# A change to a kernel

A Trainium2 kernel in raw Bass. Each change is traced through the code before it is run; then its result is given, and at the end why.

## The inputs

The reference program's inputs, by name, type and shape:

~~~text
x: float32 [64, 2048, 24, 12]
L0_conv_pe_w: float32 [2048, 768]
L0_conv_pe_b: float32 [768]
L0_conv_ln_g: float32 [768]
L0_conv_ln_b: float32 [768]
L0_conv_in_w: float32 [768, 3072]
L0_conv_conv_w: float32 [1536, 1, 3]
L0_conv_conv_b: float32 [1536]
L0_conv_A_log: float32 [1536, 16]
L0_conv_xproj_w: float32 [1536, 80]
L0_conv_dtproj_w: float32 [48, 1536]
L0_conv_dtproj_b: float32 [1536]
L0_conv_D_param: float32 [1536]
L0_conv_out_w: float32 [1536, 2048]
L1_conv_pe_w: float32 [2048, 768]
L1_conv_pe_b: float32 [768]
L1_conv_ln_g: float32 [768]
L1_conv_ln_b: float32 [768]
L1_conv_in_w: float32 [768, 3072]
L1_conv_conv_w: float32 [1536, 1, 3]
L1_conv_conv_b: float32 [1536]
L1_conv_A_log: float32 [1536, 16]
L1_conv_xproj_w: float32 [1536, 80]
L1_conv_dtproj_w: float32 [48, 1536]
L1_conv_dtproj_b: float32 [1536]
L1_conv_D_param: float32 [1536]
L1_conv_out_w: float32 [1536, 2048]
L2_conv_pe_w: float32 [2048, 768]
L2_conv_pe_b: float32 [768]
L2_conv_ln_g: float32 [768]
L2_conv_ln_b: float32 [768]
L2_conv_in_w: float32 [768, 3072]
L2_conv_conv_w: float32 [1536, 1, 3]
L2_conv_conv_b: float32 [1536]
L2_conv_A_log: float32 [1536, 16]
L2_conv_xproj_w: float32 [1536, 80]
L2_conv_dtproj_w: float32 [48, 1536]
L2_conv_dtproj_b: float32 [1536]
L2_conv_D_param: float32 [1536]
L2_conv_out_w: float32 [1536, 2048]
L3_conv_pe_W: float32 [2048, 768]
L3_conv_pe_b: float32 [768]
L3_conv_ln_g: float32 [768]
L3_conv_ln_b: float32 [768]
L3_conv_in_W: float32 [768, 3072]
L3_conv_conv_w: float32 [1536, 1, 3]
L3_conv_conv_b: float32 [1536]
L3_conv_xproj_W: float32 [1536, 80]
L3_conv_dt_W: float32 [48, 1536]
L3_conv_dt_b: float32 [1536]
L3_conv_A_log: float32 [1536, 16]
L3_conv_D_param: float32 [1536]
L3_conv_out_W: float32 [1536, 2048]
~~~

## The kernel

This version passes the check below. Parts that the changes do not touch are left out, as marked.

~~~python
from contextlib import ExitStack
import numpy as np
import concourse.bass as bass
from concourse import mybir
ALU = mybir.AluOpType
ACT = mybir.ActivationFunctionType
AX = mybir.AxisListType
F32 = mybir.dt.float32
P = 128
LAYERS = 4
B, C, H, W = 64, 2048, 24, 12
PIX = H * W
G3 = 3
T = G3 * G3
HID, INNER, STATE, RANK = 768, 1536, 16, 48
EPS = 1e-5
GN_GROUPS = 32
CJ = C // P
KH = HID // P
KI = INNER // P
DBC = RANK + 2 * STATE
HALVES = 2
HB = B // HALVES
TOK = HB * T
QB = 4
QG = B // QB
HG = HB // QB
CHUNKS = 4
JC = CJ // CHUNKS
CHUNK = JC * TOK
# ... lines 31 to 37 stand in the diff
WT = 12
XW = KI // 3
PEW = KH * CJ // WT
NZ = 4
MT = 4
XB = QB
FREE = 1
V_PEB, V_G, V_B = 0, KH, 2 * KH
V_CW = 3 * KH
V_CB = V_CW + 3 * KI
V_DTB = V_CB + KI
V_D = V_DTB + KI
V_A = V_D + KI
NV = V_A + KI * STATE
C_ID, C_BLK, C_ONE = 0, P, 2 * P
C_RS, C_PS, C_LE, C_EN, C_IE = (3 * P + T * n for n in range(5))
NC = 3 * P + 5 * T
def interpolation(n_out):
    src = np.clip((np.arange(n_out) + 0.5) * (G3 / n_out) - 0.5, 0.0, G3 - 1.0)
# ... lines 57 to 65 left out
def constants():
# ... lines 67 to 71 left out
    py = np.kron(np.eye(G3), np.ones((1, H // G3))) / (H // G3)
    px = np.kron(np.eye(G3), np.ones((1, W // G3))) / (W // G3)
    ly = np.array([(py @ ry @ u[k]) @ u[k] / n1[k] for k in range(G3)])
    lx = np.array([(px @ rx @ u[k]) @ u[k] / n1[k] for k in range(G3)])
    e = np.sqrt(np.outer(gy, gx)).ravel()
    lam = np.outer(ly, lx).ravel()
    n = np.outer(n1, n1).ravel()
    con = np.zeros((P, NC), np.float32)
    con[:, C_ID:C_ID + P] = np.eye(P)
    lanes = P // GN_GROUPS
    con[:, C_BLK:C_BLK + P] = np.kron(np.eye(GN_GROUPS), np.ones((lanes, lanes)))
    con[:, C_ONE:C_ONE + P] = 1.0 / HID
    en = 0.5 * e / n
    con[:, C_RS:C_RS + T] = 1 / (e * en)
    con[:, C_PS:C_PS + T] = e / (lam * n * (PIX // T)) / en
    con[:, C_LE:C_LE + T] = lam / e * en
    con[:, C_EN:C_EN + T] = en ** 2
    con[:, C_IE:C_IE + T] = en / e
    rmat = np.kron(ry, rx).T
    spread = np.zeros((P, PIX), np.float32)
    for i in range(QB):
        spread[32 * i:32 * i + T] = rmat
# ... lines 94 to 100 stand in the diff
STATE_STEP = [BACK_STEP[c * JC + JC - 1] + COPY_LAG for c in range(CHUNKS)]
CHUNK_STEP = [n + 2 for n in STATE_STEP]
SUM_STEP = [n + 1 for n in CHUNK_STEP]
GN_STEP = SUM_STEP[-1] + 1
VEC_STEP = GN_STEP
PE_STEP = [GN_STEP + n for n in (2, 3, 4, 6, 7, 8)]
LN_STEP = PE_STEP[-1] + 1
# ... lines 108 to 118 stand in the diff
    def __init__(self, back, here, front):
        self.steps = []
        for n in range(STEPS):
            todo = []
            if here:
                todo += [("z", m) for m in on(n, Z_STEP)]
            if back:
                todo += [("out", j) for j in on(n, BACK_STEP)]
            if here:
                todo += [("dt", m) for m in on(n, DT_STEP) if m >= MT]
            if front:
                todo += [("pe", m) for m in on(n, PE_STEP)]
                todo += [("in", i) for i in on(n, IN_STEP)]
                todo += [("xp", i) for i in range(KI // XW) if n == XP_STEP]
                todo += [("dt", m) for m in on(n, DT_STEP) if m < MT]
            self.steps.append(todo)
        every = [e for todo in self.steps for e in todo]
        self.product = {e: i for i, e in enumerate(e for e in every if e[0] != "xp")}
        self.chunks, self.at = [], []
        for n, todo in enumerate(self.steps):
            for kind, i in todo:
# ... lines 140 to 143 left out
                elif kind in ("out", "xp"):
                    self.chunks.append((kind, i, (kind, i)))
                    self.at.append(n)
                elif kind in ("in", "z") and i % 2 == 0:
                    self.chunks.append((kind, i, (kind, i + 1)))
                    self.at.append(n)
        assert not front or [e[0] for e in self.chunks[-WR:]] == ["xp"] * WR
        self.chunk = {(kind, i): n for n, (kind, i, _) in enumerate(self.chunks)}
# ... lines 152 to 154 left out
assert ROUND[0] % MB == 0 and ROUND[1] % WR == 0
class Order:
    def __init__(self, eng, sem):
        self.eng, self.sem, self.base, self.k = eng, sem, 0, 0
    def done(self, ins):
        ins.then_inc(self.sem, 1)
        self.k += 1
    def wait(self):
        self.eng.wait_ge(self.sem, self.base + self.k)
    def link(self, ins):
        self.done(ins)
        self.wait()
    def loop(self, start, end, per):
        return _OrderLoop(self, start, end, per)
class _OrderLoop:
# ... lines 170 to 178 left out
    def __exit__(self, *e):
        o = self.o
        if e[0] is None:
            assert o.k == self.per, (o.k, self.per)
        self.fori.__exit__(*e)
        o.base, o.k = self.base, self.k + (self.end - self.start) * self.per
def functionals(dve, o, S, M, ct, out, tmp, freed=None):
    a0, a1, a2, d0, d1, d2, m01, m23, a01, aw, dw, mdiff, msum = tmp
    for g, (a, d) in enumerate(((a0, d0), (a1, d1), (a2, d2))):
# ... lines 188 to 192 left out
    ins = dve.tensor_tensor(a01, a0, a1, ALU.add)
# ... lines 194 to 197 left out
    o.done(dve.scalar_tensor_tensor(aw, a1, 0.25, a0, ALU.mult, ALU.add))
    o.done(dve.tensor_tensor(out[3], d0, d1, ALU.add))
    o.done(dve.scalar_tensor_tensor(dw, d1, 0.75, d0, ALU.mult, ALU.add))
# ... lines 201 to 206 left out
    o.done(dve.scalar_tensor_tensor(out[4], a2, -2.0, a01, ALU.mult, ALU.add))
    o.done(dve.scalar_tensor_tensor(a0, a2, -1.25, aw, ALU.mult, ALU.add))
    o.done(dve.scalar_tensor_tensor(d0, d2, 0.25, dw, ALU.mult, ALU.add))
    o.wait()
    o.done(dve.scalar_tensor_tensor(out[2], mdiff, 3 * ct, a0, ALU.mult, ALU.add))
    o.done(dve.scalar_tensor_tensor(out[1], msum, -ct, d0, ALU.mult, ALU.add))
    o.wait()
FUNCTIONALS = 20
def to_points(dve, o, src, dst):
    o.done(dve.tensor_tensor(dst(0), src(0), src(2), ALU.add))
    o.done(dve.scalar_tensor_tensor(dst(1), src(2), -2.0, src(0), ALU.mult, ALU.add))
    o.wait()
    o.link(dve.tensor_tensor(dst(2), dst(0), src(1), ALU.subtract))
    o.link(dve.tensor_tensor(dst(0), dst(0), src(1), ALU.add))
def to_modes(dve, o, src, dst, ready=None):
# ... lines 222 to 224 left out
    o.link(dve.scalar_tensor_tensor(dst(2), src(1), -2.0, dst(0), ALU.mult, ALU.add))
# ... lines 226 to 228 left out
    else:
        o.link(last)
# ... lines 231 to 236 left out
def statistics(nc, sb, ps, sem, x, con_d, pr_d, s_d, cperp):
# ... lines 238 to 273 left out
    with nc.Block() as block:
# ... lines 275 to 318 left out
        def _(act):
# ... lines 320 to 322 left out
            def images(g, k):
                for i in range(QB):
                    act.wait_ge(x_full[i], (g + 1) * 16)
                    for n in range(2):
                        act.wait_ge(x_squared, FREE + (g * QB + i) * 2 + n)
                        act.activation(junk[:, 0:half], xb[:, i, n * half:(n + 1) * half], ACT.Square,
                                       accum_out=sumsq[:, bass.ds(g * QB + i, 1), n:n + 1]).then_inc(x_squared, 1)
                    act.wait_ge(x_squared, FREE + (g * QB + i + 1) * 2)
                    if i == 0:
                        act.wait_ge(ysum_free, FREE + g)
                    act.wait_ge(x_summed, g * QB + i + 1)
                    act.activation(ysum[:, k, i, :].rearrange("p (c n) -> p c n", c=CHUNKS), sums[:, i % 2, :, 0:JC * 6 * W],
                                   ACT.Copy).then_inc(ysum_full, 1)
            scales = energy_scales()
            def square(g):
                act.wait_ge(staged, g + 1)
                for k, scale in enumerate(scales):
                    ins = act.activation(sq_r[:].rearrange("p (j b k) -> p j b k", b=QB, k=T)[:, :, :, k], stage[:, 0, :, :, k],
                                         ACT.Square, scale=scale)
                ins.then_inc(r_squared, 1)
            images(0, 0)
            with act.Fori(0, QG // 2 - 1) as n:
                for k in range(2):
                    images(n * 2 + k + 1, 1 - k)
                    square(n * 2 + k)
            images(QG - 1, 1)
# ... lines 349 to 351 left out
        def _(dve):
# ... lines 353 to 355 left out
            def image(g, i):
# ... lines 357 to 363 left out
                o.done(dve.scalar_tensor_tensor(ymom[:, i, :], row_b[:, 0, :], 3.0, row_b[:, 1, :], ALU.mult, ALU.add))
# ... lines 365 to 372 left out
            def group(g, k, following):
# ... lines 374 to 389 left out
                st = stage[:].rearrange("p a j b (y x) -> p a b j y x", x=G3)
# ... lines 391 to 394 left out
                for kx in range(G3):
                    fx = (0, 3, 4)[kx]
                    dve.tensor_tensor(st[:, 0, :, :, :, kx], z[:, kx, :, :, 0:3], spread(rs[:, :, kx], 3), ALU.mult)
                    dve.tensor_tensor(st[:, 1, :, :, 0, kx], z[:, fx, :, :, 0],
                                      pscale[:, 0:1, kx].unsqueeze(1).broadcast_to([P, QB, CJ]), ALU.mult)
                    ins = dve.tensor_tensor(st[:, 1, :, :, 1:3, kx], z[:, fx, :, :, 3:5],
                                            spread(pscale[:, 1:3, kx], 2), ALU.mult)
# ... lines 402 to 404 left out
                        image(g + 1, i)
                dve.wait_ge(r_squared, g + 1)
                o.done(dve.tensor_reduce(esum[:], sq_r[:].rearrange("p (j b k) -> p b j k", b=QB, k=T), AX.XY, ALU.add))
                dve.wait_ge(x_squared, FREE + (g + 1) * QB * 2)
                sv2 = sumsq[:, bass.ds(g * QB, QB), :]
                o.link(dve.tensor_tensor(etot[:], sv2[:, :, 0], sv2[:, :, 1], ALU.add))
                dve.tensor_tensor(cperp[:, bass.ds(g * QB, QB)], etot[:], esum[:], ALU.subtract)
            for i in range(QB):
                image(0, i)
            with o.loop(0, QG // 2 - 1, 2 * per) as n:
                for k in range(2):
                    group(n * 2 + k, k, True)
            group(QG - 2, 0, True)
            group(QG - 1, 1, False)
def layers(nc, sb, ps, sem, con_d, vec_d, pe_d, in_d, xp_d, dt_d, out_d, pr_d, s_d, bc_d, cperp):
    con = sb("con", [P, NC], F32)
    vec = sb("vec", [P, 2, NV], F32)
    half_cw = sb("half_cw", [P, 4 * KI], F32)
    neg_a = sb("neg_a", [P, 2, KI * STATE], F32)
# ... lines 424 to 443 stand in the diff
    tok2 = xr[:, RING:RING + 2, :].rearrange("p k n -> p (k n)")[:, 0:KH * TOK]
    mm_ps = ps("mm_ps", [P, MB, 512], F32)
    ln_ps = ps("ln_ps", [P, 512], F32)
    gm_ps = ln_ps[:, 512 - HB:512]
    work_ps = ps("work_ps", [P, 3 * 512], F32)
    drive_ps = work_ps[:, 0:NS * TOK]
    wt_ps = work_ps[:, NS * TOK:(NS + 1) * TOK]
    ge_ps = ln_ps[:, 0:TOK]
    xp_ps = ln_ps
    con_full = sem("con_full")
    vec_full = sem("vec_full")
    w_full = [sem(f"w_full{i}") for i in range(WR)]
    pr_full = [sem(f"pr_full{i}") for i in range(2)]
    s_full = [sem(f"s_full{i}") for i in range(2)]
    s_stored = [sem(f"s_stored{i}") for i in range(2)]
    pr_added = [sem(f"pr_added{i}") for i in range(2)]
    bc_stored = sem("bc_stored")
    b_full = [sem(f"b_full{q}") for q in range(NQ)]
    c_full = [sem(f"c_full{q}") for q in range(NQ)]
    mm_done = sem("mm_done")
    mm_free = [sem(f"mm_free{i}") for i in range(MB)]
    r_sq = sem("r_sq")
    ge_done = sem("ge_done")
    gn_var, gn_std = sem("gn_var"), sem("gn_std")
    pn_ready = sem("pn_ready")
    tok_points, tok_biased = sem("tok_points"), sem("tok_biased")
    ln_sum, ln_std = sem("ln_sum"), sem("ln_std")
    tok_centred, tok_sq, tok_normed = sem("tok_centred"), sem("tok_sq"), sem("tok_normed")
    h_ready = sem("h_ready")
    xs_mid, conv_tanh, u_ready = sem("xs_mid"), sem("conv_tanh"), sem("u_ready")
    z_tanh = sem("z_tanh")
    xp_done, dbc_ready = sem("xp_done"), sem("dbc_ready")
    dtw_full = sem("dtw_full")
# ... lines 477 to 483 stand in the diff
    yhat_ready = sem("yhat_ready")
    cgrp_sum, cgrp_read = sem("cgrp_sum"), sem("cgrp_read")
    sp_steps = sem("sp_steps")
    own_d, own_a = sem("dve_own"), sem("act_own")
    ident = con[:, C_ID:C_ID + P]
    LAST = LAYERS * HALVES - 1
    GROUPS = KI // MT
    def totals(h, m):
        return odd[:] if m % 2 else xy[:, h, KI * TOK:KI * TOK + NS * TOK]
    def p_and_r(h, c):
        return xr[:, h * CHUNKS + c:RING + c % 2 + 1:RING + c % 2 - h * CHUNKS - c, :]
# ... lines 495 to 501 stand in the diff
        def __init__(self, plan, s, l, h, before, rounds, back, here, front, ago=None):
            self.plan, self.s, self.l, self.h = plan, s, l, h
            self.products, self.chunks, self.turns = before[0], before[1], rounds * (ROUND[1] // WR)
            self.rounds, self.uses = rounds * ROUND[0], rounds * (ROUND[0] // MB)
            self.back, self.here, self.front, self.ago = back, here, front, ago
        def made(self, *e):
            return self.rounds + self.products + self.plan.product[e] + 1
        def bank(self, *e):
            n = self.products + self.plan.product[e]
            return n % MB, self.uses + n // MB
        def used(self, *e):
            n = self.products + self.plan.product[e]
            return [self.uses + (n + MB - k) // MB for k in range(MB)]
        def weights(self, *e):
            n = self.chunks + self.plan.chunk[e]
            return n % WR, self.turns + n // WR + 1
    def each_slot(run, loop):
        def after(*plans):
            return sum(len(p.product) for p in plans), sum(len(p.chunks) for p in plans)
# ... lines 521 to 532 left out
    with nc.Block() as block:
        @block.sync
        def _(sp):
# ... lines 536 to 543 left out
            def load_s(h, c):
                sp.dma_start(lds[:, c % 2, :], s_d[h, c]).then_inc(s_full[c % 2], 16)
            def store_s(t, h, c):
# ... lines 547 to 549 left out
                sp.dma_start(s_d[h, c], lds[:, c % 2, :]).then_inc(s_stored[c % 2], 16)
            def load_pr(t, s, h, c):
                if c < 2 and t.here is not None:
                    after(h_ready, s * KH)
                if c < 2 and t.back is not None:
                    after(scanned, t.s * STEPS)
# ... lines 556 to 587 left out
            def spread(s, h):
# ... lines 589 to 594 left out
                for q in range(NQ + 1):
                    if q < NQ:
                        if again:
                            after(driven, s * STEPS - NQ + q + 1)
                        states(slice(q * NS, (q + 1) * NS), b_full[q])
                    if q > 0:
                        if again:
                            after(weighted, s * STEPS - NQ + q)
                        states(slice(STATE + (q - 1) * NS, STATE + q * NS), c_full[q - 1])
            def run(t):
# ... lines 605 to 611 left out
                for n, (kind, i, _) in enumerate(plan.chunks):
                    if n == VEC_CHUNK and plan is MIDDLE:
                        load_vec(t, s, h)
                    if n == 2 and t.here is not None:
# ... lines 616 to 619 left out
                    if n == 2 and t.here is not None and t.front is not None:
# ... lines 621 to 624 left out
                    if (kind, i) == ("xp", 0):
                        if t.here is not None:
# ... lines 627 to 630 left out
                    elif plan is ENDING:
                        after(*finished(t.ago, t.ago.plan.chunks[n - WR][2]))
                    elif plan is not FIRST:
                        after(xp_done, KI // XW * t.s + n + 1)
                    w_d, l, c = {"out": (out_d, t.back, i), "pe": (pe_d, t.front, i), "in": (in_d, t.front, i // 2),
                                 "xp": (xp_d, t.front, i), "z": (in_d, t.here, KI // 2 + i // 2)}[kind]
                    src = row(w_d, l, c)
                    k = (t.chunks + n) % WR
                    sp.dma_start(wring[:, k, 0:src.shape[1]], src).then_inc(w_full[k], 16)
                state_upto(t, s, h, STEPS, done)
            each_slot(run, sp.Fori)
        @block.gpsimd
        def _(pool):
            half = NS // 2 * TOK
            def weigh(s, h, n):
                m, q = n // NQ, n % NQ
                v = st[:, n % NST, :].rearrange("p (n t) -> p n t", t=TOK)
                to = v if q else totals(h, m).rearrange("p (n t) -> p n t", t=TOK)
                if m == 0:
                    pool.wait_ge(c_full[q], (s + 1) * 16)
                pool.wait_ge(scanned, s * STEPS + n + 1)
                pool.tensor_tensor(to, v, bc[:, STATE + q * NS:STATE + (q + 1) * NS, :], ALU.mult).then_inc(weighted, 1)
            def add(s, h, n):
                pool.wait_ge(weighted, s * STEPS + n + 1)
                to, q = totals(h, n // NQ), n % NQ
                if n >= STEPS - NQ:
                    if q > 1:
# ... lines 658 to 671 stand in the diff
                pool.wait_ge(y_halved, s * KI + m + 1)
                pool.tensor_tensor(yacc[:, 0:TOK], yacc[:, 0:TOK], yacc[:, TOK:2 * TOK], ALU.add).then_inc(y_summed, 1)
                pool.wait_ge(y_summed, s * KI + m + 1)
                pool.wait_ge(skips, s * KI + m + 1)
                pool.tensor_tensor(u, u, yacc[:, 0:TOK], ALU.add).then_inc(y_skipped, 1)
                k, uses = t.bank("z", m)
                pool.wait_ge(mm_free[k], FREE + uses + 1)
                pool.wait_ge(y_skipped, s * KI + m + 1)
                pool.tensor_tensor(u, u, zs[:, m % NZ, :], ALU.mult).then_inc(gated, 1)
            def add_state(t, h, c):
                for j in range(c * JC, (c + 1) * JC):
                    k, n = t.bank("out", j)
                    pool.wait_ge(mm_free[k], FREE + n + 1)
                pool.wait_ge(pr_full[c % 2], ((t.s + 1) * (CHUNKS // 2) + c // 2 + 1) * 32)
                pool.sem_inc(pool_steps, 1)
                pool.dma_start(p_and_r(h, c), twice(lds[:, c % 2, :]), accum_op=ALU.add).then_inc(pr_added[c % 2], 16)
            def run(t):
# ... lines 689 to 698 stand in the diff
                if t.here is not None:
                    add(t.s, t.h, STEPS - 1)
                    gate(t, KI - 1)
            each_slot(run, pool.Fori)
        @block.tensor
        def _(pe):
            pe.wait_ge(con_full, 16)
            blk = con[:, C_BLK:C_BLK + P]
            one = con[:, C_ONE:C_ONE + P]
            pe.matmul(ln_ps[:, 0:B], blk, cperp[:], start=True, stop=True).then_inc(cgrp_sum, 1)
            pe.wait_ge(cgrp_read, 1)
            def product(t, e, ksteps, lhs, rhs, plus=None):
                k, uses = t.bank(*e)
                pe.wait_ge(mm_free[k], FREE + uses)
                for n in range(ksteps):
                    ins = pe.matmul(mm_ps[:, k, 0:TOK], lhs(n), rhs(n), start=(n == 0), stop=(not plus and n == ksteps - 1))
                if plus:
                    ins = pe.matmul(mm_ps[:, k, 0:TOK], ident, plus(), start=False, stop=True)
                ins.then_inc(mm_done, 1)
# ... lines 718 to 721 left out
            def project(t, e):
                (kind, i), s, h, f, hf = e, t.s, t.h, t.s + 1, 1 - t.h
                if kind == "out":
# ... lines 725 to 727 left out
                    def state_before():
# ... lines 729 to 731 left out
                        return chunk4(lds[:, c % 2, :])[:, :, i % JC, :]
# ... lines 733 to 745 left out
                if kind == "in":
                    w = weights(t, kind, i - i % 2)[:, i % 2 * KH * P:]
                    def normed(n):
                        if i == 0:
                            pe.wait_ge(h_ready, f * KH + n + 1)
                        return hid[:, hf, n * TOK:(n + 1) * TOK]
                    product(t, e, KH, lambda n: w[:, n * P:(n + 1) * P], normed)
                if kind == "xp":
                    w = weights(t, kind, i)
                    for n in range(XW):
                        m = i * XW + n
                        if m % MT == 0:
                            pe.wait_ge(u_ready, f * GROUPS + m // MT + 1)
# ... lines 759 to 766 left out
                if kind == "z":
                    w = weights(t, kind, i - i % 2)[:, i % 2 * KH * P:]
                    product(t, e, KH, lambda n: w[:, n * P:(n + 1) * P], lambda n: hid[:, h, n * TOK:(n + 1) * TOK])
            def norm_sums(t, s, h, n):
                for c in on(n, SUM_STEP):
# ... lines 772 to 781 left out
                    for j in range(JC):
                        ins = pe.matmul(ge_ps, blk, rv[:, :, j, :], start=False,
                                        stop=(c == CHUNKS - 1 and j == JC - 1), skip_group_check=True)
                    ins.then_inc(ge_done, 1)
                for when, src, there in ((LN_STEP + 1, tok, tok_biased), (LN_STEP + 2, tok2, tok_sq)):
                    if n == when:
                        for m in range(KH):
                            pe.wait_ge(there, s * KH + m + 1)
                            ins = pe.matmul(ln_ps[:, 0:TOK], one, src[:, m * TOK:(m + 1) * TOK], start=(m == 0),
                                            stop=(m == KH - 1))
                        ins.then_inc(ln_sum, 1)
            def run(t):
                for n in range(STEPS):
# ... lines 795 to 800 left out
        def _(act):
            o = Order(act, own_a)
            def step_sizes(t, s, h, g):
                if g == 0:
                    act.wait_ge(u_ready, (s + 1) * GROUPS)
                for m in range(g * MT, (g + 1) * MT):
                    k = t.bank("dt", m)[0]
                    act.wait_ge(mm_done, t.made("dt", m))
                    act.activation(xy[:, h, m * TOK:(m + 1) * TOK], mm_ps[:, k, 0:TOK], ACT.Identity,
                                   bias=vec[:, h, V_DTB + m:V_DTB + m + 1]).then_inc(mm_free[k], 1)
                for k, uses in enumerate(t.used("dt", (g + 1) * MT - 1)):
                    act.wait_ge(mm_free[k], FREE + uses)
                act.wait_ge(delta_ready, FREE + s * GROUPS + g)
                o.link(act.activation(softp, xy[:, h, g * MT * TOK:(g + 1) * MT * TOK], ACT.Abs))
                o.link(act.activation(softp, softp, ACT.Exp, scale=-1.0))
                act.activation(softp, softp, ACT.Ln, bias=1.0).then_inc(sp_ready, 1)
            def front_step(t, s, h, n):
                if n == VEC_STEP:
                    act.wait_ge(vec_full, (s + 1) * 16)
                    o.done(act.activation(half_cw[:], vec[:, h, V_CW:V_CW + 4 * KI], ACT.Copy, scale=0.5))
                    o.link(act.activation(neg_a[:, h, :], vec[:, h, V_A:V_A + KI * STATE], ACT.Exp))
                    o.link(act.activation(neg_a[:, h, :], neg_a[:, h, :], ACT.Copy, scale=-1.0))
                for c in on(n, CHUNK_STEP):
                    if t.back is not None:
                        act.wait_ge(pr_added[c % 2], ((t.s - 1) * (CHUNKS // 2) + c // 2 + 1) * 16)
                    else:
                        act.wait_ge(pr_full[c % 2], (s * (CHUNKS // 2) + c // 2 + 1) * 32)
                    act.activation(ldr[c % 2], ldr[c % 2], ACT.Square).then_inc(r_sq, 1)
                if n == GN_STEP:
                    act.wait_ge(gn_var, s + 1)
                    act.activation(small[:, 3, :], small[:, 3, :], ACT.Sqrt).then_inc(gn_std, 1)
                if n == LN_STEP:
                    act.wait_ge(tok_points, s + 1)
                    for m in range(KH):
                        v = tok[:, m * TOK:(m + 1) * TOK]
                        act.activation(v, v, ACT.Identity, bias=vec[:, h, V_PEB + m:V_PEB + m + 1]).then_inc(tok_biased, 1)
                if n == LN_STEP + 1:
                    act.wait_ge(tok_centred, s + 1)
                    for m in range(KH):
                        v = slice(m * TOK, (m + 1) * TOK)
# ... lines 841 to 847 stand in the diff
                        act.activation(hid[:, h, v], tok[:, v], ACT.Identity, scale=vec[:, h, V_G + m:V_G + m + 1],
                                       bias=vec[:, h, V_B + m:V_B + m + 1]).then_inc(h_ready, 1)
                for i in on(n, IN_STEP):
                    act.wait_ge(mm_done, t.made("in", i))
                    act.activation(us[:, h, i * TOK:(i + 1) * TOK], mm_ps[:, t.bank("in", i)[0], 0:TOK], ACT.Identity,
                                   scale=half_cw[:, i * 3 + 1:i * 3 + 2],
                                   bias=half_cw[:, i + 3 * KI:i + 3 * KI + 1]).then_inc(xs_mid, 1)
                for g in on(n, TANH_STEP):
                    some = slice(g * MT * TOK, (g + 1) * MT * TOK)
                    for k, uses in enumerate(t.used("in", g * MT + MT - 1)):
                        act.wait_ge(mm_free[k], FREE + uses)
                    act.activation(xy[:, h, some], us[:, h, some], ACT.Tanh).then_inc(conv_tanh, 1)
                if n == XP_STEP:
                    act.wait_ge(xp_done, KI // XW * (s + 1))
                    act.activation(dbc[:], xp_ps[0:DBC, 0:TOK], ACT.Copy).then_inc(dbc_ready, 1)
                if n == DT_STEP[0]:
                    step_sizes(t, s, h, 0)
            def copy_out(t, n):
                for j in on(n - COPY_LAG, BACK_STEP):
                    c, k = j // JC, t.bank("out", j)[0]
                    act.wait_ge(mm_done, t.made("out", j))
                    act.activation(chunk4(lds[:, c % 2, :])[:, :, j % JC, :],
                                   mm_ps[:, k, 0:TOK].rearrange("p (g n) -> p g n", g=HG), ACT.Copy).then_inc(mm_free[k], 1)
            def factors(s, h, n, func, bias):
                m, q = n // NQ, n % NQ
                if n == 0:
                    act.wait_ge(dA_zero, 1)
                if n % (MT * NQ) == 0:
                    act.wait_ge(delta_ready, FREE + s * GROUPS + n // (MT * NQ) + 1)
                if n >= NDA or not isinstance(s, int) or s > 0:
                    act.wait_ge(scanned, s * STEPS + n - NDA + 1)
                d = xy[:, h, m * TOK:(m + 1) * TOK].rearrange("p (b t) -> p b t", t=T)[:, :, 1:T]
                for t in range(NS):
                    v = dA[:, n % NDA, t * TOK:(t + 1) * TOK].rearrange("p (b t) -> p b t", t=T)[:, :, 1:T]
                    a = m * STATE + q * NS + t
                    ins = act.activation(v, d, func, bias=bias, scale=neg_a[:, h, a:a + 1])
                ins.then_inc(dA_ready, 1)
            def ahead(s, l, h, n):
                if isinstance(l, int):
                    factors(s, h, n, *((ACT.Exp, 0.0) if l < LAYERS - 1 else (ACT.Identity, 1.0)))
                elif h == 1:
                    factors(s, h, n, ACT.Exp, 0.0)
                else:
                    with act.If(l < LAYERS - 1):
                        factors(s, h, n, ACT.Exp, 0.0)
                    with act.Else():
                        factors(s, h, n, ACT.Identity, 1.0)
# ... lines 895 to 904 stand in the diff
                        for g in range(1, GROUPS):
                            if n == DT_STEP[g * MT] + SIZES_LAG:
                                step_sizes(t, t.s, t.h, g)
                    if t.front is not None:
                        front_step(t, t.s + 1, 1 - t.h, n)
                    if here and n % NQ == SKIP_STEP:
                        m = n // NQ
                        u = us[:, t.h, m * TOK:(m + 1) * TOK]
                        act.wait_ge(driven, t.s * STEPS + m * NQ + 1)
                        act.activation(u, u, ACT.Identity, bias=0.0, scale=vec[:, t.h, V_D + m:V_D + m + 1]).then_inc(skips, 1)
                    if here:
                        for m in on(n - 1, Z_STEP):
                            act.wait_ge(mm_done, t.made("z", m))
                            if m >= NZ or not isinstance(t.s, int) or t.s > 0:
                                act.wait_ge(gated, t.s * KI + m - NZ + 1)
                            act.activation(zs[:, m % NZ, :], mm_ps[:, t.bank("z", m)[0], 0:TOK], ACT.Tanh,
                                           scale=0.5).then_inc(z_tanh, 1)
            each_slot(run, lambda a, b: o.loop(a, b, HALVES * (3 + 2 * GROUPS)))
        @block.vector
        def _(dve):
# ... lines 925 to 932 left out
            en = con[:, C_EN:C_EN + T].unsqueeze(1).broadcast_to([P, HB, T])
            dve.wait_ge(cgrp_sum, 1)
            dve.tensor_scalar(cgrp[:], ln_ps[:, 0:B], 1.0, None, ALU.mult).then_inc(cgrp_read, 1)
            dve.wait_ge(cgrp_read, 1)
            def images(v):
                return v.rearrange("p (b t) -> p b t", t=T)
            def read_out(t, *e):
                for k, uses in enumerate(t.used(*e)):
                    dve.wait_ge(mm_free[k], FREE + uses)
            def back_step(t, s, h, n):
                if n == YHAT_STEP:
                    modes(s, h, GROUPS - 1)
            def step_sizes(s, h, g):
                dve.wait_ge(sp_ready, s * GROUPS + g + 1)
                v = xy[:, h, g * MT * TOK:(g + 1) * MT * TOK]
                dve.scalar_tensor_tensor(v, v, 0.0, softp, ALU.max, ALU.add).then_inc(delta_ready, 1)
            def front_step(t, s, h, n):
                mean, esum, _, var, _ = (small[:, i, :] for i in range(5))
                mean_ps, mm2_ps, rstd_ps = (work_ps[:, (NS + 1) * TOK + i * HB:(NS + 1) * TOK + (i + 1) * HB] for i in range(3))
                if n == GN_STEP:
# ... lines 953 to 962 stand in the diff
                    dve.tensor_scalar(var, rstd_ps, 1.0 / (C // GN_GROUPS * PIX), EPS, ALU.mult, ALU.add).then_inc(gn_var, 1)
                    for c in range(CHUNKS):
                        v = xy[:, h, c * CHUNK:(c + 1) * CHUNK].rearrange("p (g j b k) -> p g j b k", j=JC, b=QB, k=T)[:, :, :, :, 0]
                        mb = mean_ps.rearrange("p (g b) -> p g b", b=QB).unsqueeze(2).broadcast_to([P, HG, JC, QB])
                        o.done(dve.tensor_tensor(v, v, mb, ALU.subtract))
                if n == GN_STEP + 1:
                    dve.wait_ge(gn_std, s + 1)
                    o.link(dve.reciprocal(rstd_ps, var))
                    if t.here is not None:
                        dve.wait_ge(scanned, (s - 1) * STEPS + n + 1)
                    scale = drive_ps[:, 0:TOK]
                    o.link(dve.tensor_scalar(images(scale), rstd_ps.unsqueeze(2).broadcast_to([P, HB, T]), 1.0, None, ALU.mult))
                    for c in range(CHUNKS):
                        v = chunk4(xy[:, h, c * CHUNK:(c + 1) * CHUNK])
                        rb = scale.rearrange("p (g n) -> p g n", g=HG).unsqueeze(2).broadcast_to([P, HG, JC, QB * T])
                        dve.tensor_tensor(v, v, rb, ALU.mult).then_inc(pn_ready, 1)
                for m in on(n - 1, PE_STEP):
                    k = t.bank("pe", m)[0]
                    dve.wait_ge(mm_done, t.made("pe", m))
                    dve.tensor_tensor(images(tok[:, m * TOK:(m + 1) * TOK]), images(mm_ps[:, k, 0:TOK]), le,
                                      ALU.mult).then_inc(mm_free[k], 1)
                tk = tok.rearrange("p (m n) -> p m n", n=TOK)
                def over_m(v):
                    return v.unsqueeze(1).broadcast_to([P, KH, TOK])
                if n == LN_STEP:
                    read_out(t, "pe", KH - 1)
                    to_points(dve, o, along_x(tok, KH * HB), along_x(tok2, KH * HB))
                    yi, yo = along_y(tok2, KH * HB), along_y(tok, KH * HB)
                    o.done(dve.tensor_tensor(yo(0), yi(0), yi(2), ALU.add))
                    o.done(dve.scalar_tensor_tensor(yo(1), yi(2), -2.0, yi(0), ALU.mult, ALU.add))
                    o.wait()
                    o.link(dve.tensor_tensor(yo(2), yo(0), yi(1), ALU.subtract))
                    dve.tensor_tensor(yo(0), yo(0), yi(1), ALU.add).then_inc(tok_points, 1)
                if n == LN_STEP + 1:
                    dve.wait_ge(ln_sum, 2 * s + 1)
                    dve.tensor_tensor(tk, tk, over_m(ln_ps[:, 0:TOK]), ALU.subtract).then_inc(tok_centred, 1)
                if n == LN_STEP + 2:
                    dve.wait_ge(ln_std, s + 1)
# ... lines 1001 to 1007 stand in the diff
                    k = t.bank("in", i)[0]
                    dve.wait_ge(xs_mid, s * KI + i + 1)
                    uv, pv = images(us[:, h, i * TOK:(i + 1) * TOK]), images(mm_ps[:, k, 0:TOK])
                    o.link(dve.scalar_tensor_tensor(uv[:, :, 1:T], pv[:, :, 0:T - 1], half_cw[:, i * 3:i * 3 + 1],
                                                    uv[:, :, 1:T], ALU.mult, ALU.add))
                    dve.scalar_tensor_tensor(uv[:, :, 0:T - 1], pv[:, :, 1:T], half_cw[:, i * 3 + 2:i * 3 + 3],
                                             uv[:, :, 0:T - 1], ALU.mult, ALU.add).then_inc(mm_free[k], 1)
                for g in on(n, TANH_STEP):
                    some = slice(g * MT * TOK, (g + 1) * MT * TOK)
                    dve.wait_ge(conv_tanh, s * GROUPS + g + 1)
                    dve.scalar_tensor_tensor(us[:, h, some], xy[:, h, some], 1.0, us[:, h, some], ALU.add, ALU.mult
                                             ).then_inc(u_ready, 1)
                if n == STEPS - 1:
                    step_sizes(s, h, 0)
            def drive(t, s, h, n):
                m, q = n // NQ, n % NQ
                if t.front is not None:
                    if n == GN_STEP + 2:
                        dve.wait_ge(pn_ready, (s + 2) * CHUNKS)
                    if n == LN_STEP + 3:
                        dve.wait_ge(tok_normed, s + 2)
                if n == 0:
                    dve.wait_ge(u_ready, (s + 1) * GROUPS)
                if n % (MT * NQ) == 0:
                    dve.wait_ge(delta_ready, FREE + s * GROUPS + n // (MT * NQ) + 1)
                if q == 0:
                    tile = slice(m * TOK, (m + 1) * TOK)
                    o.link(dve.tensor_tensor(wt_ps, xy[:, h, tile], us[:, h, tile], ALU.mult))
                if m == 0:
                    dve.wait_ge(b_full[q], (s + 1) * 16)
                if n > 0 or not isinstance(s, int) or s > 0:
                    dve.wait_ge(scanned, s * STEPS + n)
                dve.tensor_tensor(drive_ps.rearrange("p (n t) -> p n t", t=TOK), bc[:, q * NS:(q + 1) * NS, :],
                                  wt_ps.unsqueeze(1).broadcast_to([P, NS, TOK]), ALU.mult).then_inc(driven, 1)
            def recurrence(t, s, h, n):
                drive(t, s, h, n)
                dve.wait_ge(dA_ready, s * STEPS + n + 1)
                if n >= NST or not isinstance(s, int) or s > 0:
                    if (n - NST) % NQ == 0:
# ... lines 1047 to 1054 stand in the diff
                dve.wait_ge(gated, s * KI + (g + 1) * MT)
                some = slice(g * MT * TOK, (g + 1) * MT * TOK)
                uv, tmp = us[:, h, some], xy[:, h, some]
                to_modes(dve, o, along_x(uv, MT * HB), along_x(tmp, MT * HB))
                to_modes(dve, o, along_y(tmp, MT * HB), along_y(uv, MT * HB), yhat_ready if g == GROUPS - 1 else None)
            def run(t):
                s, h = t.s, t.h
                for n in range(STEPS):
                    if t.here is not None:
                        recurrence(t, s, h, n)
                        if n % (MT * NQ) == MODES_STEP and n > MT * NQ:
                            modes(s, h, n // (MT * NQ) - 1)
                        for m in on(n - 2, Z_STEP):
                            dve.wait_ge(z_tanh, s * KI + m + 1)
                            k = t.bank("z", m)[0]
                            dve.scalar_tensor_tensor(zs[:, m % NZ, :], zs[:, m % NZ, :], 1.0, mm_ps[:, k, 0:TOK],
                                                     ALU.add, ALU.mult).then_inc(mm_free[k], 1)
                    if t.back is not None:
                        back_step(t, s - 1, 1 - h, n)
                    if t.front is not None:
                        front_step(t, s + 1, 1 - h, n)
                    if t.here is not None:
                        for g in range(1, GROUPS):
                            if n == DT_STEP[g * MT] + SIZES_LAG + 2:
                                step_sizes(s, h, g)
            per = 7 + 4 + 2 + 7 + 1 + KI + KI + 8 * (KI // MT) - 1
            each_slot(run, lambda a, b: o.loop(a, b, HALVES * per))
def apply(nc, sb, ps, sem, x, con_d, spread_d, s_d, out):
# ... lines 1083 to 1110 left out
    with nc.Block() as block:
# ... lines 1112 to 1183 left out
        def _(dve):
# ... lines 1185 to 1190 left out
            def points_of(k, uses):
# ... lines 1192 to 1194 left out
                o.link(dve.tensor_tensor(v, v, ie, ALU.mult))
# ... lines 1196 to 1236 left out
def kernel(**inputs):
# ... lines 1238 to 1247 left out
    arrays = {
# ... lines 1249 to 1251 left out
        "vec": np.stack([np.concatenate([cols(w["pe_b"], KH), cols(w["ln_g"], KH), cols(w["ln_b"], KH),
                                         cols(w["conv_w"], KI), cols(w["conv_b"], KI), cols(w["dtproj_b"], KI),
                                         cols(w["D_param"], KI), cols(w["A_log"], KI)], axis=1) for w in ls]),
        "pe": np.stack([w["pe_w"].reshape(P, CJ, KH, P).transpose(2, 1, 0, 3).reshape(PEW, WT, P, P)
                        .transpose(0, 2, 1, 3).reshape(PEW, P, WT * P) for w in ls]),
        "inp": np.stack([w["in_w"].reshape(KH, P, KI, 2, P).transpose(2, 1, 3, 0, 4).reshape(KI, P, 2 * KH * P) for w in ls]),
# ... lines 1258 to 1267 left out
~~~

## The check

Each version is built for the chip and then run in the instruction-level simulator with its race detector on. The run must end, and the outputs must be finite and agree with the reference within bounds. A version can fail by a data race, a semaphore race, a deadlock, NaN or inf, wrong values, a read of memory that it has not written, or a refusal by the build. The simulator fills memory that was never written with NaN and refuses most reads of bytes that still belong to an earlier tile. The race detector takes semaphore waits and drains, with what follows from them, as order. Queue order serves between TensorE's matmuls and transposes, except in the row-tile case below; on another engine it does not order a compute instruction's write after an earlier compute instruction's read, whatever the distance. It also counts as data races, when nothing orders them, two engines on one PSUM bank and 32-partition quadrant, reads included; two matmuls from different row tiles of one tiling mode into one bank and quadrant; and two Pool instructions in which different Q7 cores both read or both write the same 16 partitions, the cores being counted from each operand's start partition. A wait on an engine's compute instruction covers its earlier compute instructions. Most reads of SBUF or PSUM bytes last written under another tensor's name are refused, padding included.

## Change 1, to the kernel above

~~~diff
--- before.py
+++ after.py
@@ -31,7 +31,7 @@
 PACK = JC * QB * T
 NQ = 4
 NS = STATE // NQ
-NDA, NST = 2, 4
+NDA, NST = 3, 4
 STEPS = KI * NQ
 MB = 4
 WR = 3
@@ -94,7 +94,7 @@
     return con, spread
 YHAT_STEP = 1
 VEC_CHUNK = 8
-MODES_STEP = 3
+MODES_STEP = 4
 SKIP_STEP = 1
 BACK_STEP = [4, 5, 6, 7, 7, 8, 9, 10, 12, 13, 13, 14, 14, 15, 16, 17]
 COPY_LAG = 2
@@ -108,11 +108,11 @@
 IN_STEP = [LN_STEP + n for n in (4, 4, 5, 5, 6, 6, 7, 7, 8, 8, 9, 9)]
 TANH_STEP = [IN_STEP[g * MT + MT - 1] + 2 for g in range(KI // MT)]
 XP_STEP = TANH_STEP[-1]
-DT_STEP = [[XP_STEP + 1, 8, 21][m // MT] for m in range(KI)]
+DT_STEP = [[XP_STEP + 1, 8, 18][m // MT] for m in range(KI)]
 SIZES_LAG = 2
 Z_STEP = [n for n in (0, 5, 13, GN_STEP + 1, LN_STEP, IN_STEP[-1] + 1) for _ in range(2)]
 assert DT_STEP[0] < STEPS - 2
-assert all((m - NZ) * NQ + 6 <= n <= m * NQ + 2 for m, n in enumerate(Z_STEP))
+assert all((m - NZ) * NQ + 7 <= n <= m * NQ + 2 for m, n in enumerate(Z_STEP))
 def on(n, steps):
     return [i for i, at in enumerate(steps) if at == n]
 class Plan:
@@ -424,20 +424,20 @@
     wring = sb("wring", [P, WR, WT * P], F32)
     dtw = sb("dtw", [RANK, INNER], F32)
     xr = sb("xr", [P, HALVES * CHUNKS + 2, CHUNK], F32)
-    tok = sb("tok", [P, KH * TOK], F32)
     lds = sb("lds", [P, 2, CHUNK], F32)
     us = sb("us", [P, 2, KI * TOK], F32)
     hid = sb("hid", [P, 2, KH * TOK], F32)
     zs = sb("zs", [P, NZ, TOK], F32)
     dbc = sb("dbc", [DBC, TOK], F32)
-    softp = tok[:, 0:MT * TOK]
+    softp = sb("softp", [P, MT * TOK], F32)[:, :]
+    tok = lds[:, :, :].rearrange("p k n -> p (k n)")[:, 0:KH * TOK]
+    rexp = softp[:, 0:TOK]
     bc = sb("bc", [P, 2 * STATE, TOK], F32)
     dA = sb("dA", [P, NDA, NS * TOK], F32)
     st = sb("st", [P, NST, NS * TOK], F32)
     odd = sb("odd", [P, NS * TOK], F32)
     cgrp = sb("cgrp", [P, B], F32)
     small = sb("small", [P, 5, HB], F32)
-    rexp = sb("rexp", [P, TOK], F32)
     RING = HALVES * CHUNKS
     xy = xr[:, 0:RING, :].rearrange("p (h c) n -> p h (c n)", h=HALVES)
     ldr = [xr[:, RING + k, :] for k in range(2)]
@@ -477,7 +477,8 @@
     sp_ready, delta_ready = sem("sp_ready"), sem("delta_ready")
     dA_zero, dA_ready = sem("dA_zero"), sem("dA_ready")
     driven, scanned = sem("driven"), sem("scanned")
-    weighted, added, added_last = sem("weighted"), sem("added"), sem("added_last")
+    added_first, added = sem("added_first"), {q: sem(f"added{q}") for q in (2, 3)}
+    weighted, added_last = sem("weighted"), sem("added_last")
     pool_steps = sem("pool_steps")
     y_halved, y_summed, y_skipped, gated = sem("y_halved"), sem("y_summed"), sem("y_skipped"), sem("gated")
     skips = sem("skips")
@@ -495,7 +496,7 @@
     def twice(v):
         return v.unsqueeze(1).broadcast_to([P, 2, CHUNK])
     def adds(s, n):
-        return s * (KI - 1) * (NQ - 1) + n // NQ * (NQ - 1) + n % NQ
+        return s * (KI - 1) + n // NQ + 1
     def chunk4(buf):
         return buf.rearrange("p (g j n) -> p g j n", j=JC, n=QB * T)
     class Slot:
@@ -658,14 +659,19 @@
                         pool.wait_ge(added_last, s * (NQ - 1) + q - 1)
                     pool.tensor_tensor(to, to, st[:, n % NST, :], ALU.add).then_inc(added_last, 1)
                     return
-                if q > 1:
-                    pool.wait_ge(added, adds(s, n - 1) * 16)
+                if q == 1:
+                    pool.tensor_tensor(to, to, st[:, n % NST, :], ALU.add).then_inc(added_first, 1)
+                    return
+                if q == 2:
+                    pool.wait_ge(added_first, s * (KI - 1) + n // NQ + 1)
+                else:
+                    pool.wait_ge(added[q - 1], adds(s, n) * 16)
                 pool.sem_inc(pool_steps, 1)
-                pool.dma_start(to, st[:, n % NST, :], accum_op=ALU.add).then_inc(added, 16)
+                pool.dma_start(to, st[:, n % NST, :], accum_op=ALU.add).then_inc(added[q], 16)
             def gate(t, m):
                 s, u, yacc = t.s, us[:, t.h, m * TOK:(m + 1) * TOK], totals(t.h, m)
                 if m < KI - 1:
-                    pool.wait_ge(added, adds(s, m * NQ + NQ - 1) * 16)
+                    pool.wait_ge(added[NQ - 1], adds(s, m * NQ) * 16)
                 else:
                     pool.wait_ge(added_last, (s + 1) * (NQ - 1))
                 pool.tensor_tensor(yacc[:, 0:half], yacc[:, 0:half], yacc[:, half:2 * half], ALU.add).then_inc(y_halved, 1)
@@ -689,10 +695,13 @@
                 for n in range(STEPS):
                     if t.here is not None:
                         weigh(t.s, t.h, n)
-                        if n > 0 and (n - 1) % NQ:
+                        m, q = n // NQ, n % NQ
+                        if q in (1, 2):
+                            add(t.s, t.h, n)
+                        if q == 0 and m > 0:
                             add(t.s, t.h, n - 1)
-                        elif n > NQ:
-                            gate(t, n // NQ - 1)
+                        if q == 2 and m > 0:
+                            gate(t, m - 1)
                     if t.back is not None and t.front is not None:
                         for c in on(n, STATE_STEP):
                             add_state(t, 1 - t.h, c)
@@ -841,7 +850,7 @@
                         act.activation(tok2[:, v], tok[:, v], ACT.Square).then_inc(tok_sq, 1)
                 if n == LN_STEP + 2:
                     act.wait_ge(ln_sum, 2 * s + 2)
-                    act.activation(rexp[:], ln_ps[:, 0:TOK], ACT.Sqrt, bias=EPS).then_inc(ln_std, 1)
+                    act.activation(rexp, ln_ps[:, 0:TOK], ACT.Sqrt, bias=EPS).then_inc(ln_std, 1)
                     act.wait_ge(tok_normed, s + 1)
                     for m in range(KH):
                         v = slice(m * TOK, (m + 1) * TOK)
@@ -895,10 +904,11 @@
             def run(t):
                 here = t.here is not None
                 if here:
-                    ahead(t.s, t.l, t.h, 0)
+                    for n in range(NDA - 1):
+                        ahead(t.s, t.l, t.h, n)
                 for n in range(STEPS):
-                    if here and n + 1 < STEPS:
-                        ahead(t.s, t.l, t.h, n + 1)
+                    if here and n + NDA - 1 < STEPS:
+                        ahead(t.s, t.l, t.h, n + NDA - 1)
                     if t.back is not None:
                         copy_out(t, n)
                     if here:
@@ -953,10 +963,10 @@
                     dve.wait_ge(ge_done, (s + 1) * CHUNKS)
                     o.done(dve.tensor_scalar(mean, gm_ps, 1.0 / (C // GN_GROUPS), None, ALU.mult))
                     o.done(dve.tensor_scalar(mean_ps, gm_ps, 1.0 / (C // GN_GROUPS), None, ALU.mult))
-                    o.done(dve.tensor_tensor(images(rexp[:]), images(ge_ps), en, ALU.mult))
+                    o.done(dve.tensor_tensor(images(rexp), images(ge_ps), en, ALU.mult))
                     o.wait()
                     o.done(dve.tensor_tensor(mm2_ps, mean, mean_ps, ALU.mult))
-                    o.link(dve.tensor_reduce(rstd_ps, images(rexp[:]), AX.X, ALU.add))
+                    o.link(dve.tensor_reduce(rstd_ps, images(rexp), AX.X, ALU.add))
                     o.done(dve.tensor_tensor(esum, rstd_ps, cgrp[:, h * HB:(h + 1) * HB], ALU.add))
                     o.wait()
                     o.link(dve.scalar_tensor_tensor(rstd_ps, mm2_ps, -float(C // GN_GROUPS) * (0.25 * PIX / T ** 2), esum, ALU.mult, ALU.add))
@@ -1001,7 +1011,7 @@
                     if t.here is not None:
                         dve.wait_ge(scanned, (s - 1) * STEPS + n + 1)
                     scale = drive_ps[:, 0:TOK]
-                    o.link(dve.reciprocal(scale, rexp[:]))
+                    o.link(dve.reciprocal(scale, rexp))
                     dve.wait_ge(tok_centred, s + 1)
                     dve.tensor_tensor(tk, tk, over_m(scale), ALU.mult).then_inc(tok_normed, 1)
                 for i in on(n - 1, IN_STEP):
@@ -1047,8 +1057,10 @@
                         dve.wait_ge(weighted, s * STEPS + n - NST + 1)
                     elif n < NST:
                         dve.wait_ge(added_last, (s - 1) * (NQ - 1) + (n - NST) % NQ)
+                    elif (n - NST) % NQ == 1:
+                        dve.wait_ge(added_first, s * (KI - 1) + (n - NST) // NQ + 1)
                     else:
-                        dve.wait_ge(added, adds(s, n - NST) * 16)
+                        dve.wait_ge(added[(n - NST) % NQ], adds(s, n - NST) * 16)
                 dve.wait_ge(driven, s * STEPS + n + 1)
                 dve.tensor_tensor_scan(st[:, n % NST, :], dA[:, n % NDA, :], drive_ps, 0.0, ALU.mult, ALU.add).then_inc(scanned, 1)
             def modes(s, h, g):
~~~

### Trace

1. The diff, hunk by hunk.
- `NDA` 2 to 3: dA gets a third slot.
- `MODES_STEP` 3 to 4; last `DT_STEP` group 21 to 18; the `Z_STEP` assert is tightened to +7.
- Buffers: `softp` becomes its own tensor, `tok` becomes a view of `lds`, `rexp` a view of `softp`.
- Semaphores: `added` splits into `added_first`, `added[2]`, `added[3]`; `adds` is recounted.
- Pool: the q = 1 sum becomes a tensor_tensor; adds and gates move.
- ACT: `ahead` runs two steps in front.
- `rexp[:]` becomes `rexp`; the DVE waits follow the new semaphores.

2. Sizes: TOK = 288, CHUNK = 1152, KI = 12, STEPS = 48. SBUF bytes per partition: con 1716, vec 2256, half_cw 192, neg_a 1536, wring 18432, dtw 6144, xr 46080, lds 9216, us 27648, hid 13824, zs 4608, dbc 1152, softp 4608, bc 36864, dA 13824, st 18432, odd 4608, cgrp 256, small 640, cperp 256. The sum is 212292. The Trainium skill's SBUF page gives about 208 KiB usable. It fits with about 500 bytes; padding con and vec to 32 bytes costs 28. Growth over the passing code is 1152 bytes. Constants kept elsewhere are not printed, so a small doubt stays.

3. Steps: `STATE_STEP` = 9, 12, 16, 19; `CHUNK_STEP` = 11, 14, 18, 21; GN_STEP = 23; PE_STEP = 25, 26, 27, 29, 30, 31; LN_STEP = 32; XP_STEP = 43. Z_STEP = 0, 0, 5, 5, 13, 13, 24, 24, 32, 32, 42, 42. The tightest assert term is m = 10, 31 <= 42 <= 42; m = 6 gives 15 <= 24 <= 26. Both hold.

4. dA: does ACT overwrite a slot still being scanned? `factors` waits `scanned >= s*48 + n - 2`, so scan n-3 is complete, and 48 % 3 = 0 keeps the slots aligned between halves. At entry, n = 0 and 1 wait for s*48-2 and s*48-1, which the previous slot reaches. n = 16 is prepared at ACT step 14 and needs group 1's delta, made by DVE at 8+4 = 12. n = 32 is prepared at step 30, with group 2 made at 22. No cycle. The memset behind `dA_zero` is left out.

5. Pool adds, first trip m = 0: step 0 weighs into the total; step 1 weighs and adds q = 1 after `weighted` 2; step 2 waits `added_first` 1 and starts the q = 2 DMA; step 4 waits `added[2]` 16 and starts the q = 3 DMA; step 6 gates after `added[3]` 16. DVE scan 4 waits `weighted` 1, scan 5 `added_first` 1, scan 6 `added[2]` 16, scan 7 `added[3]` 16. Each is issued by pool step 4 at the latest, which needs only scan 4. Last trips: m = 10 gates at step 46; m = 11 uses `added_last`, its q = 3 add and gate following the loop.

6. Can two DMAs meet one wait? The q = 2 DMA of m+1 comes after the q = 3 add of m, which waited `added[2]`. The q = 3 DMA of m+1, at step 4m+8, follows gate(m), which waited `added[3]`. One increment of 16 is outstanding per semaphore. Counts `s*11 + m + 1` match 11 DMAs per slot. Total reuse: weigh of m+2 follows the `y_skipped` wait in gate(m). These close.

7. `softp` against `rexp`: DVE reads softp for group 2 at step 22 and writes rexp at step 23 on the same engine, where order does not cover a write after a read. Step 23 begins with `recurrence`, whose `dve.wait_ge(driven, s * STEPS + n + 1)` names an instruction issued after that read, and so covers it. Group 0 rewrites softp at ACT step 44, after ACT waited `tok_normed`, beyond DVE's linked reciprocal. Group 1 waits `delta_ready`. Closed.

8. Group 2's products at PE step 18 need the banks of out 12 to 15, freed by ACT copies at steps 16 to 19; ACT reads the results at 20. No deadlock. modes(0) at step 20 waits for gated 4, from Pool step 18; that closes too.

9. `tok` in `lds`: it spans columns 0 to 1727, all of lds[0] and 576 columns of lds[1]. Names agree, since both are one tensor. Users of lds in a slot with back: load_s, PE's old state, ACT `copy_out` to step 19, Pool's accumulate DMA and `sp.dma_start(s_d[h, c], lds[:, c % 2, :])`. DVE first writes tok at step 26.

10. Accumulate DMAs against tok: ACT waits `pr_added` at CHUNK_STEP 18 and 21, then squares, `r_sq`, PE sums, and DVE waits `ge_done`. ACT copies and PE reads lie before that through `mm_free`, which Pool waits. Closed.

11. Stores against tok: chunks 2 and 3 are stored from lds[0] and lds[1] after step-16 and step-19 copies. Their completion is `s_stored`. Does DVE, at step 26, follow it? Its waits there are `mm_done`, and back through PE: the pe weights' `w_full`, `pn_ready`, `ge_done`, `r_sq`, `pr_added`. None carries `s_stored`; Pool's `add_state` waits only mm_free and pr_full. The skill's DMA page says only the full completion count shows a DMA has finished, so issue of the store earlier on the SP queue alone does not show that. One route left is SP itself waiting `s_stored` for chunks 2 and 3 before it starts a pe weight load. Chunks 0 and 1 are followed by load_s of 2 and 3; after chunks 2 and 3 the next load_s is the next slot's. Lines 556 to 587 are left out.

12. If SP did wait that early to load the next state, load_s would write lds around step 20 to 34, under tok. If it loads later, the store's read of lds and DVE's write at 26 have no printed order. In the later case load_s also has to follow `h_ready`: load_pr waits it for c < 2, but whether load_s comes after it is in the left-out lines. The diff adds no SP line for either.

13. Weighing: the accumulation, dA, and softp changes close by count, and space fits narrowly. The risk is the tok view of lds, with a store DMA reading bytes that DVE rewrites and no `s_stored` wait on the printed path to DVE. The forecast is a data race, with doubt from the hidden SP lines.

Verdict before the run: it fails with a data race (chance of passing: 42 in 100).

### Result

The version passed the check. It also gave the right result on a Trainium2 chip.

## Why change 1 passed

A near version failed with a semaphore race:

~~~text
SemaphoreRace: Pool (I-2502) increments semaphore 173:added from 32 to 48 and is not ordered after DVE (I-10640)'s wait for it >= 32, which can be met by Pool (I-2492) (incremented it to 32) and also by this update: on hardware the wait may pass after either.
~~~

From that version to this one:

~~~diff
--- before.py
+++ after.py
@@ -478,6 +478,6 @@
     dA_zero, dA_ready = sem("dA_zero"), sem("dA_ready")
     driven, scanned = sem("driven"), sem("scanned")
-    added_first = sem("added_first")
-    weighted, added, added_last = sem("weighted"), sem("added"), sem("added_last")
+    added_first, added = sem("added_first"), {q: sem(f"added{q}") for q in (2, 3)}
+    weighted, added_last = sem("weighted"), sem("added_last")
     pool_steps = sem("pool_steps")
     y_halved, y_summed, y_skipped, gated = sem("y_halved"), sem("y_summed"), sem("y_skipped"), sem("gated")
@@ -497,5 +497,5 @@
         return v.unsqueeze(1).broadcast_to([P, 2, CHUNK])
     def adds(s, n):
-        return s * (KI - 1) * (NQ - 2) + n // NQ * (NQ - 2) + n % NQ - 1
+        return s * (KI - 1) + n // NQ + 1
     def chunk4(buf):
         return buf.rearrange("p (g j n) -> p g j n", j=JC, n=QB * T)
@@ -666,11 +666,11 @@
                     pool.wait_ge(added_first, s * (KI - 1) + n // NQ + 1)
                 else:
-                    pool.wait_ge(added, adds(s, n - 1) * 16)
+                    pool.wait_ge(added[q - 1], adds(s, n) * 16)
                 pool.sem_inc(pool_steps, 1)
-                pool.dma_start(to, st[:, n % NST, :], accum_op=ALU.add).then_inc(added, 16)
+                pool.dma_start(to, st[:, n % NST, :], accum_op=ALU.add).then_inc(added[q], 16)
             def gate(t, m):
                 s, u, yacc = t.s, us[:, t.h, m * TOK:(m + 1) * TOK], totals(t.h, m)
                 if m < KI - 1:
-                    pool.wait_ge(added, adds(s, m * NQ + NQ - 1) * 16)
+                    pool.wait_ge(added[NQ - 1], adds(s, m * NQ) * 16)
                 else:
                     pool.wait_ge(added_last, (s + 1) * (NQ - 1))
@@ -1061,5 +1061,5 @@
                         dve.wait_ge(added_first, s * (KI - 1) + (n - NST) // NQ + 1)
                     else:
-                        dve.wait_ge(added, adds(s, n - NST) * 16)
+                        dve.wait_ge(added[(n - NST) % NQ], adds(s, n - NST) * 16)
                 dve.wait_ge(driven, s * STEPS + n + 1)
                 dve.tensor_tensor_scan(st[:, n % NST, :], dA[:, n % NDA, :], drive_ps, 0.0, ALU.mult, ALU.add).then_inc(scanned, 1)
~~~

The riskiest place is DVE's wait before it reuses an `st` slot. In the near version q = 2 and q = 3 share `added`. With s = 0 the counts are 16 and 32 for m = 0, and 48 for q = 2 of m = 1. These match the message: DVE's wait for 32 is likely the one before scan 7. Pool issues the DMA to 48 in step 6, after `weighted` 7, which needs scan 6 only and comes before `gate(t, 0)`. Nothing puts it after the wait before scan 7, and Pool first waits for 32 in that gate, so the DMA that makes 32 may still be in flight.

With `added[q]`, DVE's wait for slot n - NST before scan n is met by one increment. The next increment on that semaphore is `add` of step n, which waits `weighted` at s * STEPS + n + 1. `weigh` of step n waits `scanned` at the same count, and scan n follows the DVE wait. For q = 3 this is the add of n = 7, in Pool step 8; for q = 2, that of n = 6. Across slots the same waits serve.

The rule is in the message, and the Trainium skill's DMA page agrees: two DMAs in flight on one semaphore can fill each other's count, as seen on trn2. That the near version harms a chip was not run.

The trace in hindsight. Steps 11 and 12 carried the wrong forecast. Step 11 says "None carries `s_stored`" of the printed waits, and step 13 turns that into a data race. The printed lines give neither the `s_stored` waits nor the place of `load_s`. An absence there is an open question, not evidence of a missing order, and the run found no such race in the passing version. Step 12's "around step 20 to 34" for `load_s` has no printed support.

Step 6 reached the split semaphores and rightly judged them sound from Pool's own waits: Pool waits for each full count before it issues the next DMA on that semaphore. It did not name the second waiter, `dve.wait_ge(added[(n - NST) % NQ], adds(s, n - NST) * 16)`. The printed chain `added[q]`, `weighted`, `scanned` shows that each later increment follows that wait.

The counts of steps 2, 3, 4 and 8 hold on recounting.

To carry over. When DMAs that may be in flight together count on one semaphore, check that each increment is ordered after every wait for the count before it, or after the increments which that wait counted, as when its DMA is issued only after a wait for that full count. The kernel before the change shares `added` and passes in the second way: Pool waits for each count before it issues the next DMA, although DVE waits on `added` too.
